# A change to a kernel

A Trainium2 kernel in Tile for eight cores. Each change is traced through the code before it is run; then its result is given, and at the end why.

## The reference

~~~python
import numpy as np
import jax
import jax.numpy as jnp
def _softmax(x, axis=-1):
    return jax.nn.softmax(x, axis=axis)
def _gelu(x):
    return jax.nn.gelu(x, approximate=True)
def _silu(x):
    return jax.nn.silu(x)
def _sigmoid(x):
    return jax.nn.sigmoid(x)
def _layernorm(x, axis=-1, eps=1e-05):
    m = jnp.mean(x, axis=axis, keepdims=True)
    v = jnp.var(x, axis=axis, keepdims=True)
    return (x - m) / jnp.sqrt(v + eps)
def _scatter_add(tgt, idx, src, axis=0):
    return tgt.at[idx].add(src)
def _segment_sum(src, seg, n):
    return jax.ops.segment_sum(src, seg, n)
kernel_name = 'mk_adaln_d1_jaxref_r4_a2eb44'
def setup_float32(seed: int=0):
    np.random.seed(seed)
    _w = jnp.asarray
    def _L0_attn_setup():
        import jax, jax.numpy as jnp
        import numpy as np
        D_MODEL = 256
        N_HEADS = 16
        HEAD_DIM = D_MODEL // N_HEADS
        LORA_RANK = 16
        LORA_SCALING = 1.0 / LORA_RANK
        def lora_linear(x, w, a, b):
            return x @ w.T + LORA_SCALING * (x @ a.T @ b.T)
        key = jax.random.key(0)
        ks = jax.random.split(key, 14)
        B, S = (4, 512)
        def w(k, shape, scale=0.02):
            return jax.random.normal(k, shape, dtype=jnp.float32) * scale
        inp = {'x': jax.random.normal(ks[0], (B, S, D_MODEL), dtype=jnp.float32), 'wq': w(ks[1], (D_MODEL, D_MODEL)), 'aq': w(ks[2], (LORA_RANK, D_MODEL)), 'bq': w(ks[3], (D_MODEL, LORA_RANK)), 'wk': w(ks[4], (D_MODEL, D_MODEL)), 'ak': w(ks[5], (LORA_RANK, D_MODEL)), 'bk': w(ks[6], (D_MODEL, LORA_RANK)), 'wv': w(ks[7], (D_MODEL, D_MODEL)), 'av': w(ks[8], (LORA_RANK, D_MODEL)), 'bv': w(ks[9], (D_MODEL, LORA_RANK)), 'wo': w(ks[10], (D_MODEL, D_MODEL)), 'ao': w(ks[11], (LORA_RANK, D_MODEL)), 'bo': w(ks[12], (D_MODEL, LORA_RANK))}
        return inp
    _L0_attn_in = _L0_attn_setup()
    def _L0_ffn_setup():
        import jax, jax.numpy as jnp
        import numpy as np
        TOP_K = 2
        key = jax.random.key(0)
        ks = jax.random.split(key, 7)
        B_, S, D, F, E, R = (2, 512, 256, 1024, 4, 4)
        x = jax.random.normal(ks[0], (B_, S, D), dtype=jnp.float32)
        Wg = jax.random.normal(ks[1], (E, D), dtype=jnp.float32) * (1.0 / np.sqrt(D))
        bg = jnp.zeros((E,), dtype=jnp.float32)
        Wi = jax.random.normal(ks[2], (F, D), dtype=jnp.float32) * (1.0 / np.sqrt(D))
        Wo = jax.random.normal(ks[3], (D, F), dtype=jnp.float32) * (1.0 / np.sqrt(F))
        A = jax.random.normal(ks[4], (E, R, D), dtype=jnp.float32) * (1.0 / np.sqrt(D))
        Bm = jax.random.normal(ks[5], (E, F, R), dtype=jnp.float32) * 0.01
        return {'x': x, 'Wg': Wg, 'bg': bg, 'Wi': Wi, 'Wo': Wo, 'A': A, 'B': Bm}
    _L0_ffn_in = _L0_ffn_setup()
    _L0_c = _w((lambda *s: np.random.randn(*s).astype(np.float32) * 0.05)(8, 256))
    _L0_wmod = _w((lambda *s: np.random.randn(*s).astype(np.float32) * 0.05)(256, 6 * 256) * 256 ** (-0.5))
    _d = {'L0_attn_x': _L0_attn_in['x'], 'L0_attn_wq': _L0_attn_in['wq'], 'L0_attn_aq': _L0_attn_in['aq'], 'L0_attn_bq': _L0_attn_in['bq'], 'L0_attn_wk': _L0_attn_in['wk'], 'L0_attn_ak': _L0_attn_in['ak'], 'L0_attn_bk': _L0_attn_in['bk'], 'L0_attn_wv': _L0_attn_in['wv'], 'L0_attn_av': _L0_attn_in['av'], 'L0_attn_bv': _L0_attn_in['bv'], 'L0_attn_wo': _L0_attn_in['wo'], 'L0_attn_ao': _L0_attn_in['ao'], 'L0_attn_bo': _L0_attn_in['bo'], 'L0_ffn_Wg': _L0_ffn_in['Wg'], 'L0_ffn_bg': _L0_ffn_in['bg'], 'L0_ffn_Wi': _L0_ffn_in['Wi'], 'L0_ffn_Wo': _L0_ffn_in['Wo'], 'L0_ffn_A': _L0_ffn_in['A'], 'L0_ffn_B': _L0_ffn_in['B'], 'L0_c': _L0_c, 'L0_wmod': _L0_wmod}
    _x0 = _d['L0_attn_x']
    _d['L0_attn_x'] = jax.random.normal(jax.random.fold_in(jax.random.key(0), 1), (8, 1024, 256), dtype=_x0.dtype)
    del _x0
    return _d
def reference_float32(L0_attn_x, L0_attn_wq, L0_attn_aq, L0_attn_bq, L0_attn_wk, L0_attn_ak, L0_attn_bk, L0_attn_wv, L0_attn_av, L0_attn_bv, L0_attn_wo, L0_attn_ao, L0_attn_bo, L0_ffn_Wg, L0_ffn_bg, L0_ffn_Wi, L0_ffn_Wo, L0_ffn_A, L0_ffn_B, L0_c, L0_wmod):
    def _L0_attn_ref(x, wq, aq, bq, wk, ak, bk, wv, av, bv, wo, ao, bo):
        import jax, jax.numpy as jnp
        import numpy as np
        D_MODEL = 256
        N_HEADS = 16
        HEAD_DIM = D_MODEL // N_HEADS
        LORA_RANK = 16
        LORA_SCALING = 1.0 / LORA_RANK
        def lora_linear(x, w, a, b):
            return x @ w.T + LORA_SCALING * (x @ a.T @ b.T)
        B, S, _ = x.shape
        def split_heads(t):
            return t.reshape(B, S, N_HEADS, HEAD_DIM).transpose(0, 2, 1, 3)
        q = split_heads(lora_linear(x, wq, aq, bq))
        k = split_heads(lora_linear(x, wk, ak, bk))
        v = split_heads(lora_linear(x, wv, av, bv))
        scores = jnp.einsum('bhqd,bhkd->bhqk', q, k) / jnp.sqrt(jnp.float32(HEAD_DIM))
        causal = jnp.tril(jnp.ones((S, S), dtype=bool))
        scores = jnp.where(causal, scores, -jnp.inf)
        attn = jax.nn.softmax(scores, axis=-1)
        ctx = jnp.einsum('bhqk,bhkd->bhqd', attn, v)
        ctx = ctx.transpose(0, 2, 1, 3).reshape(B, S, D_MODEL)
        return lora_linear(ctx, wo, ao, bo)
    def _L0_ffn_ref(x, Wg, bg, Wi, Wo, A, B):
        import jax, jax.numpy as jnp
        import numpy as np
        TOP_K = 2
        E = Wg.shape[0]
        logits = jnp.einsum('bsd,ed->bse', x, Wg) + bg
        scores = jax.nn.softmax(logits, axis=-1)
        topv, topi = jax.lax.top_k(scores, TOP_K)
        w = jnp.sum(jax.nn.one_hot(topi, E, dtype=x.dtype) * topv[..., None], axis=-2)
        base = jnp.einsum('bsd,fd->bsf', x, Wi)
        lora_low = jnp.einsum('bsd,erd->bser', x, A)
        lora = jnp.einsum('bser,efr->bsef', lora_low, B)
        h = jax.nn.relu(base[:, :, None, :] + lora)
        expert_out = jnp.einsum('bsef,df->bsed', h, Wo)
        out = jnp.einsum('bse,bsed->bsd', w, expert_out)
        return out
    x = L0_attn_x
    mod = (_silu(L0_c) @ L0_wmod).reshape(L0_c.shape[0], 6, 1, -1)
    sa, ca, ga, sb, cb, gb = (mod[:, 0], mod[:, 1], mod[:, 2], mod[:, 3], mod[:, 4], mod[:, 5])
    ga = (2 * (ga >= 0) - 1) * jnp.maximum(jnp.abs(ga), 0.25)
    gb = (2 * (gb >= 0) - 1) * jnp.maximum(jnp.abs(gb), 0.25)
    h = _layernorm(x, axis=-1) * (1 + ca) + sa
    x = x + ga * _L0_attn_ref(h, L0_attn_wq, L0_attn_aq, L0_attn_bq, L0_attn_wk, L0_attn_ak, L0_attn_bk, L0_attn_wv, L0_attn_av, L0_attn_bv, L0_attn_wo, L0_attn_ao, L0_attn_bo)
    h = _layernorm(x, axis=-1) * (1 + cb) + sb
    x = x + gb * _L0_ffn_ref(h, L0_ffn_Wg, L0_ffn_bg, L0_ffn_Wi, L0_ffn_Wo, L0_ffn_A, L0_ffn_B)
    return x
_drawn_inputs = setup_float32
def setup_float32(seed=0):
    import zlib
    import numpy as np
    out = dict(_drawn_inputs(seed))
    spreads = {'L0_ffn_bg': (0.0, 0.8)}
    factors = {'L0_attn_wq': 8.0,
     'L0_attn_aq': 8.0,
     'L0_attn_bq': 8.0,
     'L0_attn_wk': 8.0,
     'L0_attn_ak': 8.0,
     'L0_attn_bk': 8.0,
     'L0_attn_wv': 8.0,
     'L0_attn_av': 8.0,
     'L0_attn_bv': 8.0,
     'L0_attn_wo': 8.0,
     'L0_attn_ao': 8.0,
     'L0_attn_bo': 8.0,
     'L0_ffn_Wg': 3.341,
     'L0_ffn_A': 8.0,
     'L0_ffn_B': 8.0}
    for name, (base, spread) in spreads.items():
        noise = np.random.default_rng([zlib.crc32(name.encode()), seed]).standard_normal(out[name].shape)
        drawn = base * np.exp(spread * noise) if base else spread * noise
        out[name] = jnp.asarray(drawn.astype(out[name].dtype))
    for name, factor in factors.items():
        out[name] = (out[name] * factor).astype(out[name].dtype)
    return out
def setup_inputs():
    return {k: jnp.asarray(v).astype(jnp.bfloat16) for k, v in setup_float32(0).items()}
def reference(**inputs):
    out = reference_float32(**{k: v.astype(jnp.float32) for k, v in inputs.items()})
    return jax.tree.map(lambda v: v.astype(jnp.bfloat16), out)
~~~

## The kernel

This version passes the check below. Parts that the changes do not touch are left out, as marked.

~~~python
import concourse.bass as bass
from concourse import mybir
BF = mybir.dt.bfloat16
F32 = mybir.dt.float32
ALU = mybir.AluOpType
AF = mybir.ActivationFunctionType
AX = mybir.AxisListType
PSUM = bass.MemoryType.PSUM
CW = 256
ORDER = (1, 2, 0, 3)
FIN = [(2, 3), (4, 5), (0, 1), (6,), (7,)]
SHIFT = 24.0
HIGH = 100.0
LOW = 46.0
LAG = 2
def input_shard_spec():
    b = ("core_a", "core_b", "hbm")
    return {"L0_attn_x": (b, None, None), "L0_c": (b, None)}
def kernel(tc, ins, outs):
    nc = tc.nc
    out = outs[0]
    x = ins["L0_attn_x"]
    ctxs = []
    def pool(*a, **k):
        p = tc.tile_pool(*a, **k)
        ctxs.append(p)
        return p.__enter__()
    cst = pool(name="cst", bufs=1)
# ... lines 29 to 34 left out
    def width(o):
        n = 1
        for d in o.shape[1:]:
            n *= d
        return n
    def mm(o, **k):
        pe_cols[0] += width(o)
        return nc.tensor.matmul(o, **k)
    def tr(o, i, idn):
        pe_cols[0] += width(o)
        return nc.tensor.transpose(o, i, idn)
    xs = big.tile([128, 8, 256], BF, name="xs")
    def ldx(a, b):
        nc.sync.dma_start(out=xs[:, a:b, :], in_=x[:, a * 128:b * 128].rearrange("o (t p) d -> p (o t) d", p=128))
    c2 = cst.tile([2, 128], BF, name="c2")
    wmod = big.tile([128, 2, 1536], BF, name="wmod")
    wsrc = ins["L0_wmod"].rearrange("(k p) n -> p k n", p=128)
    wraw = {n: big.tile([128, 2, 256], BF, name="w" + n) for n in "qkvo"}
    Aall = cst.tile([128, 256], BF, name="Aall")
    Ball = cst.tile([128, 2, 4, 32], BF, name="Ball")
    warm = cst.tile([1, 8], F32, name="warm")
    ones = cst.tile([128, 512], BF, name="ones")
    ident = cst.tile([128, 128], BF, name="ident")
    zer = cst.tile([128, 240], BF, name="zer")
# ... lines 59 to 63 left out
    nc.gpsimd.affine_select(out=ident[:], in_=ones[:, 0:128], compare_op=ALU.is_equal, fill=0.0, base=0,
                            pattern=[[-1, 128]], channel_multiplier=1)
    def lda(n, eng):
        i = "qkvo".index(n)
        eng.dma_start(out=Aall[32 * i:32 * i + 16, :], in_=ins["L0_attn_a" + n][:, :])
    def ldb(n, eng):
        i = "qkvo".index(n)
        eng.dma_start(out=Ball[:, :, i, 0:16], in_=ins["L0_attn_b" + n].rearrange("(t p) r -> p t r", p=128))
    def ldw(n):
        nc.sync.dma_start(out=wraw[n][:], in_=ins["L0_attn_w" + n].rearrange("(t p) d -> p t d", p=128))
# ... lines 74 to 92 left out
    WiS = big.tile([128, 8, 256], BF, name="WiS")
    nc.sync.dma_start(out=WiS[:], in_=ins["L0_ffn_Wi"].rearrange("(p j) d -> p j d", j=8))
    WoS = big.tile([128, 2, 1024], BF, name="WoS")
    nc.sync.dma_start(out=WoS[:], in_=ins["L0_ffn_Wo"].rearrange("(t p) f -> p t f", p=128))
    GA = cst.tile([128, 256], BF, name="GA")
    nc.gpsimd.memset(GA[:], 0.0)
    nc.sync.dma_start(out=GA[0:4, :], in_=ins["L0_ffn_Wg"][:, :])
    nc.sync.dma_start(out=GA[4:20, :], in_=ins["L0_ffn_A"].rearrange("e r d -> (e r) d"))
    Bf = cst.tile([128, 4, 8, 4], BF, name="Bf")
    nc.sync.dma_start(out=Bf[:], in_=ins["L0_ffn_B"].rearrange("e (p j) r -> p e j r", j=8))
    bgb = cst.tile([128, 4], BF, name="bgb")
    nc.sync.dma_start(out=bgb[:], in_=ins["L0_ffn_bg"][:].partition_broadcast(128))
    pj = cst.tile([128, 4], F32, name="pj")
    pmask = cst.tile([128, 2], F32, name="pmask")
    nc.gpsimd.memset(pj[:], 1.0)
    nc.gpsimd.affine_select(out=pj[:], in_=pj[:], pattern=[[-32, 4]], compare_op=ALU.is_ge, fill=0.0, base=0,
                            channel_multiplier=1)
    nc.gpsimd.affine_select(out=pj[:], in_=pj[:], pattern=[[32, 4]], compare_op=ALU.is_ge, fill=0.0, base=15,
                            channel_multiplier=-1)
    nc.vector.tensor_reduce(pmask[:, 0:1], pj[:], AX.X, ALU.add)
    nc.vector.tensor_scalar(pmask[:, 1:2], pmask[:, 0:1], -1.0, 1.0, ALU.mult, ALU.add)
    inj = cst.tile([128, 2], F32, name="inj")
    ij = cst.tile([128, 2, 4], F32, name="ij")
    nc.gpsimd.memset(ij[:], 1.0)
    nc.gpsimd.affine_select(out=ij[:], in_=ij[:], pattern=[[16, 2], [-32, 4]], compare_op=ALU.is_equal, fill=0.0, base=-16,
                            channel_multiplier=1)
    nc.vector.tensor_reduce(inj[:], ij[:], AX.X, ALU.add)
    injq = cst.tile([128, 2], F32, name="injq")
    nc.vector.tensor_scalar(injq[:], inj[:], -4.0 * SHIFT, None, ALU.mult)
    notinj = cst.tile([128, 2], F32, name="notinj")
    nc.vector.tensor_scalar(notinj[:], inj[:], -1.0, 1.0, ALU.mult, ALU.add)
    bo = cst.tile([128, 2, 16], BF, name="bo")
    nc.gpsimd.memset(bo[:], 1.0)
    nc.gpsimd.affine_select(out=bo[:], in_=bo[:], pattern=[[128, 2], [-16, 16]], compare_op=ALU.is_ge, fill=0.0, base=0,
                            channel_multiplier=1)
    nc.gpsimd.affine_select(out=bo[:], in_=bo[:], pattern=[[-128, 2], [16, 16]], compare_op=ALU.is_ge, fill=0.0, base=15,
                            channel_multiplier=-1)
    neg = cst.tile([128, 128], BF, name="neg")
    nc.gpsimd.memset(neg[:], -1e30)
    nc.gpsimd.affine_select(out=neg[:], in_=neg[:], pattern=[[1, 128]], compare_op=ALU.is_ge, fill=0.0, base=-1,
                            channel_multiplier=-1)
    mn = cst.tile([128, 2, 2, 128], BF, name="mn")
    nc.gpsimd.memset(mn[:], 0.0)
    thr = cst.tile([128, 4, 4], F32, name="thr")
    nc.vector.memset(thr[:], 1.2e-38)
    for e in range(1, 4):
        nc.vector.memset(thr[:, e, 0:e], 0.0)
    mhalf = cst.tile([128, 2], F32, name="mhalf")
    nc.vector.memset(mhalf[:], -0.5)
    Vc = [big.tile([128, 2, 16, 17], BF, name=f"V{c}") for c in range(4)]
    lo_t = [cst.tile([128, len(f), 128], BF, name=f"lo{i}") for i, f in enumerate(FIN)]
    Bp2 = [cst.tile([128, 8, 128], BF, name=f"Bp2{i}") for i in range(2)]
    sT = cst.tile([128, 2, 2], BF, name="sT")
    def mk_silu():
        th = cst.tile([2, 128], F32, name="th")
        nc.scalar.activation(th[:], c2[:], AF.Tanh, scale=0.5)
        sl = cst.tile([2, 128], F32, name="sl")
        nc.vector.scalar_tensor_tensor(sl[:], th[:], 1.0, c2[:], ALU.add, ALU.mult)
        sl2 = cst.tile([2, 2, 128], BF, name="sl2")
        nc.vector.tensor_scalar(sl2[:, 0, :], sl[:], 0.5, None, ALU.mult)
        nc.vector.scalar_tensor_tensor(sl2[:, 1, :], sl[:], 0.5, sl2[:, 0, :], ALU.mult, ALU.subtract)
        sT_ps = ps_a.tile([128, 4], BF, name="sT_ps", tag="a")
        for hl in range(2):
            tr(sT_ps[:, 2 * hl:2 * hl + 2], sl2[:, hl, :], ident[0:2, 0:2])
        nc.vector.tensor_copy(sT[:], sT_ps[:].rearrange("p (a b) -> p a b", a=2))
    modc = cst.tile([128, 8], F32, name="modc")
    def mod_cols(first, col0):
        ps = ps_a.tile([128, 4], F32, name="modps", tag="a")
        for jj in range(2):
            for dt in range(2):
                for k in range(2):
                    for hl in range(2):
                        mm(ps[:, 2 * jj + dt:2 * jj + dt + 1],
                                         lhsT=wmod[:, k, (first + jj) * 256 + dt * 128:(first + jj) * 256 + dt * 128 + 128],
                                         rhs=sT[:, hl, k:k + 1], start=(k + hl == 0), stop=(k + hl == 2))
        nc.vector.tensor_copy(modc[:, col0:col0 + 2], ps[:, 0:2])
        nc.vector.tensor_scalar(modc[:, col0 + 2:col0 + 4], ps[:, 2:4], 1.0, None, ALU.add)
    hT = big.tile([128, 2, 1024], BF, name="hT")
    h2T = big.tile([128, 2, 1024], BF, name="h2T")
    x2 = big.tile([128, 8, 256], F32, name="x2")
    def ln_stats(src, ts):
        n = len(ts)
        mv = wk_.tile([128, 2, 2], F32, name="mv", bufs=4)
        for i, t in enumerate(ts):
            st = wk_.tile([128, 6], F32, name="st", bufs=4)
            nc.vector.bn_stats(st[:], src[:, t, :])
            nc.vector.bn_aggr(mv[:, i, :], st[:])
        ve = wk_.tile([128, 2], F32, name="ve", bufs=4)
        nc.gpsimd.tensor_scalar(ve[:, 0:n], mv[:, 0:n, 1], 1.0, 1e-5, ALU.mult, ALU.add)
        rs = wk_.tile([128, 2], F32, name="rs", bufs=4)
        nc.gpsimd.tensor_tensor(rs[:, 0:n], ve[:, 0:n], mhalf[:, 0:n], ALU.pow)
        return mv, rs
    def ln_norm(src, ts, mv, rs):
        xn = wk_.tile([128, 2, 256], BF, name="xn", bufs=4)
        for i, t in enumerate(ts):
            nc.vector.tensor_scalar(xn[:, i, :], src[:, t, :], mv[:, i, 0:1], rs[:, i:i + 1], ALU.subtract, ALU.mult)
        return xn
    def ln_tr(xn, ts, dst, mcol, act=False):
        n = len(ts)
        if act:
            pst = [ps_a.tile([128, 256], BF, name="lnps", tag="a") for _ in range(2)]
        else:
            ps = ps_a.tile([128, 2, 256], BF, name="lnps", tag="a")
            pst = [ps[:, dt] for dt in range(2)]
        for dt in range(2):
            for i in range(n):
                tr(pst[dt][:, i * 128:(i + 1) * 128], xn[:, i, dt * 128:(dt + 1) * 128], ident[:])
        for dt in range(2):
            sc, bi = modc[:, mcol + 2 + dt:mcol + 3 + dt], modc[:, mcol + dt:mcol + dt + 1]
            o = dst[:, dt, ts[0] * 128:(ts[-1] + 1) * 128]
            if act and dt == 1:
                nc.scalar.activation(o, pst[dt][:, 0:128 * n], AF.Identity, scale=sc, bias=bi)
            else:
                nc.vector.tensor_scalar(o, pst[dt][:, 0:128 * n], sc, bi, ALU.mult, ALU.add)
    Bt = cst.tile([128, 256], BF, name="Bt")
    WT = {}
    def mk_bt(lo, hi):
        bt_ps = ps_a.tile([128, 256], BF, name="bt_ps", tag="a")
        for ot in range(2):
            tr(bt_ps[lo:hi, ot * 128:(ot + 1) * 128],
                                Ball[:, ot, lo // 32:hi // 32].rearrange("p a b -> p (a b)"), ident[:])
        nc.scalar.mul(Bt[lo:hi], bt_ps[lo:hi], 1.0 / 16.0)
    def mkw(n):
        i = "qkvo".index(n)
        ps = ps_a.tile([128, 2, 256], F32, name="wps", tag="a")
        for dt in range(2):
            for ot in range(2):
                mm(ps[:, dt, ot * 128:(ot + 1) * 128], lhsT=wraw[n][:, ot, dt * 128:(dt + 1) * 128],
                                 rhs=ident[:], start=(dt + ot == 0), stop=False)
        for dt in range(2):
            mm(ps[:, dt, :], lhsT=Aall[32 * i:32 * i + 16, dt * 128:(dt + 1) * 128],
                             rhs=Bt[32 * i:32 * i + 16, :], start=False, stop=(dt == 1))
        WT[n] = big.tile([128, 2, 256], BF, name="WT" + n)
        return ps
    kX01 = [big.tile([128, 2, 512], BF, name=f"kX01{i}") for i in range(2)]
    kXc = {c: [big.tile([128, 2, 256], BF, name=f"kX{c}{i}") for i in range(2)] for c in (2, 3)}
    qXc = [[big.tile([128, 2, 256], BF, name=f"qX{c}{i}") for i in range(2)] for c in range(4)]
    def kx(par, kb):
        if kb < 4:
            return kX01[par][:, :, kb * 128:(kb + 1) * 128]
        return kXc[kb // 2][par][:, :, (kb % 2) * 128:(kb % 2 + 1) * 128]
    def qx(par, t):
        return qXc[t // 2][par][:, :, (t % 2) * 128:(t % 2 + 1) * 128]
    def proj_mm(p, n, mt, cols):
        for k in range(2):
            mm(p, lhsT=WT[n][:, k, mt * 128:(mt + 1) * 128], rhs=hT[:, k, cols], start=(k == 0), stop=(k == 1))
    def proj_v(c, act=False):
        p = ps_a.tile([128, 2, 256], F32, name="vp", tag="a")
        for mt in range(2):
            for k in range(2):
                mm(p[:, mt, :], lhsT=hT[:, k, c * CW + mt * 128:c * CW + (mt + 1) * 128],
                   rhs=WT["v"][:, k, :], start=(k == 0), stop=(k == 1))
        o, i = Vc[c][:, :, :, 0:16], p[:].rearrange("p t (h d) -> p t h d", d=16)
        if act:
            nc.scalar.copy(o, i)
        else:
            nc.vector.tensor_copy(o, i)
    def split(dst, src, ic):
        for par in range(2):
            nc.vector.tensor_scalar(dst[par][:], src[:], pmask[:, par:par + 1], ic[:, par:par + 1], ALU.mult, ALU.add)
    def proj_f(n, c):
        p = ps_a.tile([128, 2, 256], F32, name=n + "p", tag="a")
        for mt in range(2):
            proj_mm(p[:, mt, :], n, mt, slice(c * CW, (c + 1) * CW))
        f = wk_.tile([128, 2, 256], BF, name=n + "f")
        nc.vector.tensor_copy(f[:], p[:])
        return f
    def g_exact(t):
        mx = wk_.tile([128, 4, 4], F32, name="mx")
        for kb in [t] + list(range(t)):
            for jp in (0, 2):
                ps = [ps_a.tile([128, 4, 128], F32, name="Sn", tag="a") for _ in range(2)]
                if kb == t:
                    for p in ps:
                        mm(p[:], lhsT=ident[:], rhs=neg[:].unsqueeze(1).to_broadcast([128, 4, 128]), start=True, stop=False,
                           skip_group_check=True)
                for mt in range(2):
                    for par in range(2):
                        for j in (jp, jp + 1):
                            r = slice(32 * j, 32 * j + 32)
                            nc.tensor.matmul(ps[j - jp][:, 2 * mt + par, :], lhsT=qx(par, t)[r, mt, :],
                                             rhs=kx(par, kb)[r, mt, :], start=(kb != t), stop=True, skip_group_check=True)
                for j in (jp, jp + 1):
                    if kb == t:
                        nc.vector.tensor_reduce(mx[:, j, :], ps[j - jp][:], AX.X, ALU.max)
                    else:
                        m2 = wk_.tile([128, 4], F32, name="m2")
                        nc.vector.tensor_reduce(m2[:], ps[j - jp][:], AX.X, ALU.max)
                        nc.vector.tensor_tensor(mx[:, j, :], mx[:, j, :], m2[:], ALU.max)
                yield
        set_nat(mx)
        yield
        set_rows(t, ps_a.tile([128, 2, 2, 128], BF, name="mnT", tag="a"))
        yield
    def set_nat(mx):
        for par in range(2):
            o = mn[:, par].rearrange("p m (j r) -> p m j r", r=32)[:, :, :, 16 * (1 - par)]
            nc.vector.tensor_scalar(o, mx[:].rearrange("p j (m r) -> p m j r", r=2)[:, :, :, par], 4.0 * SHIFT, -1.0,
                                    ALU.add, ALU.mult)
    def set_rows(t, ps):
        for par in range(2):
            for mt in range(2):
                tr(ps[:, par, mt, :], mn[:, par, mt, :], ident[:])
        for par in range(2):
            nc.vector.scalar_tensor_tensor(qx(par, t), qx(par, t), notinj[:, par:par + 1], ps[:, par], ALU.mult, ALU.add)
    def exact_fallback(t, banks):
        mx = wk_.tile([128, 4, 4], F32, name="mx")
        n = (t + 1) * 128
        for j in range(4):
            r = slice(32 * j, 32 * j + 32)
            for i in range(4):
                mt, par = divmod(i, 2)
                for b, k0 in enumerate(range(0, n, 512)):
                    ps, k1 = banks[b], min(n, k0 + 512)
                    for s0, tl in ((0, kX01), (512, kXc[2]), (768, kXc[3])):
                        a, e = max(k0, s0), min(k1, s0 + tl[0].shape[2])
                        if a < e:
                            nc.tensor.matmul(ps[:, a - k0:e - k0], lhsT=qx(par, t)[r, mt, :], rhs=tl[par][r, mt, a - s0:e - s0],
                                             start=True, stop=(e < n), skip_group_check=True)
                    if k1 == n:
                        nc.tensor.matmul(ps[:, n - 128 - k0:n - k0], lhsT=ident[:], rhs=neg[:], start=False, stop=True,
                                         skip_group_check=True)
                    if b == 0:
                        nc.vector.tensor_reduce(mx[:, j, i:i + 1], ps[:, 0:k1 - k0], AX.X, ALU.max)
                    else:
                        m2 = wk_.tile([128, 4], F32, name="m2")
                        nc.vector.tensor_reduce(m2[:, 0:1], ps[:, 0:k1 - k0], AX.X, ALU.max)
                        nc.vector.tensor_tensor(mx[:, j, i:i + 1], mx[:, j, i:i + 1], m2[:, 0:1], ALU.max)
        set_nat(mx)
        set_rows(t, banks[2])
    kmx = cst.tile([16, 1], F32, name="kmx")
    kbs = cst.tile([16, 1], F32, name="kbs")
    flg = {c: cst.tile([1, 1], mybir.dt.int32, name=f"flg{c}") for c in (1, 2, 3)}
    def flag(c, qm):
        kc = wk_.tile([16, 1], F32, name="kc")
        nc.vector.scalar_tensor_tensor(kc[:], kmx[:], 1.0 / (16.0 * HIGH * HIGH), kbs[:], ALU.mult, ALU.max)
        vi = wk_.tile([16, 1], BF, name="vi")
        nc.vector.tensor_scalar(vi[:], qm, kc[:], 1.0, ALU.mult, ALU.is_ge)
        return vi
    def flag_mm(c, vi):
        ps = ps_a.tile([1, 1], F32, name="vps", tag="a")
        mm(ps[:], lhsT=vi[:], rhs=ones[0:16, 0:1], start=True, stop=True)
        nc.vector.tensor_copy(flg[c][:], ps[:])
    def guard(c):
        rv = nc.values_load(flg[c][0:1, 0:1], min_val=0, max_val=16)
        banks = [ps_a.tile([128, 512], F32, name="Sn", tag="a") for _ in range(2)]
        banks.append(ps_a.tile([128, 2, 2, 128], BF, name="mnT", tag="a"))
        with tc.If(rv > 0):
            for t in (2 * c, 2 * c + 1):
                exact_fallback(t, banks)
    def g_proj(c):
        ts = (2 * c, 2 * c + 1)
        mv, rs = ln_stats(xs, ts)
        yield
        yield
        xn = ln_norm(xs, ts, mv, rs)
        yield
        ln_tr(xn, ts, hT, 0)
        yield
        kf = proj_f("k", c)
        sk = wk_.tile([128, 2, 256], BF, name="sk")
        nc.gpsimd.tensor_tensor(sk[:], kf[:], kf[:], ALU.mult)
        yield
        split(kXc[c], kf, inj)
        qf = proj_f("q", c)
        sq = wk_.tile([128, 2, 256], BF, name="sq")
        nc.gpsimd.tensor_tensor(sq[:], qf[:], qf[:], ALU.mult)
        yield
        split(qXc[c], qf, injq)
        proj_v(c)
        yield
        yield
        ps = ps_a.tile([16, 2, 256], F32, name="nps", tag="a")
        for i, f in enumerate((sk, sq)):
            for mt in range(2):
                mm(ps[:, i, :], lhsT=bo[:, mt, :], rhs=f[:, mt, :], start=(mt == 0), stop=(mt == 1))
        nm = wk_.tile([16, 2], F32, name="nm")
        nc.vector.tensor_reduce(nm[:], ps[:], AX.X, ALU.max)
        nc.vector.tensor_tensor(kmx[:], kmx[:], nm[:, 0:1], ALU.max)
        vi = flag(c, nm[:, 1:2])
        yield
        yield
        flag_mm(c, vi)
        yield
        yield
    quads = []
    for c in ORDER:
        for t in (2 * c, 2 * c + 1):
            order = [t] + list(range(t))
            for n, kb in enumerate(order):
                quads.append((t, kb, n == 0, n == len(order) - 1))
    Sx, Px, cns, cxs = {}, {}, {}, [None]
    def q_scores(u):
        t, kb, first, last = quads[u]
        Sx[u] = [ps_a.tile([128, 2, 2, 128], F32, name="S", tag="a") for _ in range(4)]
        for jp in (0, 2):
            for mt in range(2):
                for par in range(2):
                    for j in (jp, jp + 1):
                        r = slice(32 * j, 32 * j + 32)
                        nc.tensor.matmul(Sx[u][j][:, mt, par, :], lhsT=kx(par, kb)[r, mt, :],
                                         rhs=qx(par, t)[r, mt, :], start=True, stop=True)
    def q_exp(u):
        t, kb, first, last = quads[u]
        S = Sx.pop(u)
        Px[u] = []
        for j in range(4):
            P = pp.tile([128, 4, 128], BF, name="P")
            Px[u].append(P)
            nc.scalar.activation(P[:], S[j][:].rearrange("p m r q -> p (m r) q"), AF.Exp, scale=0.25)
            if kb == t:
                nc.gpsimd.affine_select(out=P[:], in_=P[:], pattern=[[0, 4], [1, 128]],
                                        compare_op=ALU.is_ge, fill=0.0, base=0, channel_multiplier=-1)
    def q_pv(u):
        t, kb, first, last = quads[u]
        Ps = Px.pop(u)
        if first:
            cxs[0] = ps_c.tile([128, 512], F32, name="cx")
        cx = cxs[0][:, 0:272].rearrange("p (j m r e) -> p j m r e", j=4, m=2, r=2)
        for j in range(4):
            for m in range(2):
                for par in range(2):
                    i = 2 * m + par
                    nc.tensor.matmul(cx[:, j, m, par, :], lhsT=Ps[j][:, i, :], rhs=Vc[kb // 2][:, kb % 2, 8 * m + 2 * j + par, :],
                                     start=(first and j + i == 0), stop=(last and j + i == 6), skip_group_check=True)
        if last:
            rc = wk_.tile([128, 4, 2, 2], F32, name="rc")
            nc.vector.reciprocal(rc[:], cx[:, :, :, :, 16])
            cn = cns[t] = wk_.tile([128, 2, 4, 2, 16], BF, name="cn", bufs=4)
            for m in range(2):
                nc.vector.tensor_tensor(cn[:, m], cx[:, :, m, :, 0:16],
                                        rc[:, :, m].unsqueeze(3).to_broadcast([128, 4, 2, 16]), ALU.mult)
            for i, f in enumerate(FIN):
                if f[-1] == t:
                    gens.append(g_finish(i))
    gsb = cst.tile([128, 2, 256], F32, name="gsb")
    WiT = big.tile([128, 2, 8, 128], BF, name="WiT")
    WoT = big.tile([128, 8, 256], BF, name="WoT")
    GAT = cst.tile([128, 2, 20], BF, name="GAT")
    BT = [big.tile([128, 8, 128], BF, name=f"BT{i}") for i in range(2)]
# ... lines 433 to 435 left out
    def g_prep():
        mod_cols(3, 4)
        srep = cst.tile([128, 2, 2, 128], BF, name="srep")
        nc.gpsimd.tensor_copy(srep[:], sT[:].unsqueeze(3).to_broadcast([128, 2, 2, 128]))
        yield
        yield
        graw = cst.tile([128, 512], F32, name="graw")
        for i, j in enumerate((2, 5)):
            gp = ps_a.tile([128, 256], F32, name="gp", tag="a")
            for k in range(2):
                for hl in range(2):
                    mm(gp[:], lhsT=srep[:, hl, k, :], rhs=wmod[:, k, j * 256:(j + 1) * 256],
                       start=(k + hl == 0), stop=(k + hl == 2))
            nc.vector.tensor_copy(graw[:, i * 256:(i + 1) * 256], gp[:])
            yield
        gm = cst.tile([128, 512], F32, name="gm")
        sg = cst.tile([128, 512], F32, name="sg")
        nc.vector.tensor_scalar(sg[:], graw[:], 0.0, 2.0, ALU.is_ge, ALU.mult)
        nc.vector.scalar_tensor_tensor(gm[:], graw[:], -1.0, graw[:], ALU.mult, ALU.max)
        nc.vector.tensor_scalar(gm[:], gm[:], 0.25, None, ALU.max)
        nc.vector.scalar_tensor_tensor(gsb[:].rearrange("p a b -> p (a b)"), sg[:], -1.0, gm[:], ALU.add, ALU.mult)
        yield
        ps = mkw("o")
        nc.vector.tensor_tensor(WT["o"][:], ps[:], gsb[:, 0:1, :].to_broadcast([128, 2, 256]), ALU.mult)
        done.add("out")
        yield
        for k in range(2):
            ps = ps_a.tile([128, 8, 128], BF, name="wips", tag="a")
            for j in range(8):
                tr(ps[:, j, :], WiS[:, j, k * 128:(k + 1) * 128], ident[:])
            nc.vector.tensor_copy(WiT[:, k], ps[:])
            yield
        ps = ps_a.tile([128, 2, 128], BF, name="gaps", tag="a")
        for k in range(2):
            tr(ps[:, k, :], GA[:, k * 128:(k + 1) * 128], ident[:])
        nc.vector.tensor_copy(GAT[:], ps[:, :, 0:20])
        Bs = Bf[:].rearrange("p e j r -> p j e r")
        v4 = lambda i, o0: Bp2[i][:, :, o0:o0 + 16].rearrange("p j (e r) -> p j e r", r=4)
        nc.gpsimd.tensor_copy(v4(0, 0), Bs)
        nc.gpsimd.tensor_copy(v4(1, 16), Bs)
        nc.gpsimd.tensor_scalar(v4(1, 0), Bs, -1.0, None, ALU.mult)
        yield
        for jh in range(2):
            ps = ps_a.tile([128, 4, 256], BF, name="wops", tag="a")
            for j in range(4):
                for t in range(2):
                    src = WoS[:, t, :].rearrange("p (q j) -> p j q", j=8)[:, jh * 4 + j, :]
                    tr(ps[:, j, t * 128:(t + 1) * 128], src, ident[:])
            nc.vector.tensor_tensor(WoT[:, jh * 4:(jh + 1) * 4, :], ps[:], gsb[:, 1:2, :].to_broadcast([128, 4, 256]), ALU.mult)
            yield
        for i in range(2):
            ps = ps_a.tile([128, 8, 128], BF, name="btps", tag="a")
            for j in range(8):
                tr(ps[:, j, :], Bp2[i][:, j, :], ident[:])
            nc.vector.tensor_copy(BT[i][:], ps[:])
            yield
        done.add("ffn")
    every = [big.tile([128, 8, 256 * len(f)], BF, name=f"ev{i}") for i, f in enumerate(FIN)]
    obs = [big.tile([128, len(f), 256], BF, name=f"ob{i}") for i, f in enumerate(FIN)]
    def dummy(n, w=512):
        d = ps_a.tile([128, 512], F32, name="warmup", tag="a")
        for _ in range(n):
            mm(d[:, 0:w], lhsT=ones[:, 0:128], rhs=ones[:, 0:w], start=True, stop=True)
    def g_finish(fi):
        ts = FIN[fi]
        n = len(ts)
        W = 128 * n
# ... lines 503 to 510 left out
        cT = wk_.tile([128, 2, 256], BF, name="cT")
        ps2 = ps_a.tile([128, 2, 2, 128], BF, name="cps2", tag="a")
        for i, t in enumerate(ts):
            for k in range(2):
                tr(ps2[:, k, i, :], cns[t][:, k].rearrange("p j r d -> p (j r d)"), ident[:])
        nc.vector.tensor_copy(cT[:, :, 0:W], ps2[:, :, 0:n].rearrange("p k t q -> p k (t q)"))
        if tail:
            dummy(2)
        yield
        op = ps_a.tile([128, 2, 256], F32, name="op", tag="a")
# ... lines 521 to 538 left out
        rp = ps_a.tile([128, 2, 20], F32, name="rp", tag="a")
# ... lines 540 to 544 left out
        def f_base(ps, b):
            for f in range(nf):
                for k in range(2):
                    mm(ps[:, f, :], lhsT=WiT[:, k, nf * b + f, :], rhs=h2T[:, k, hs],
                                     start=(f + k == 0), stop=False)
        def f_lora(ps, b, s):
            for f in range(nf):
                mm(ps[:, f, :], lhsT=BT[s][:, nf * b + f, :], rhs=lT[:, 0:W], start=False,
                                 stop=(f == nf - 1), skip_group_check=(s == 1))
        if tail:
            St = [ps_a.tile([128, nf, W], F32, name="Sf", tag="a") for _ in range(2)]
# ... lines 556 to 559 left out
        R = wk_.tile([128, 2, 20], F32, name="R", bufs=3)
        L = wk_.tile([128, 2, 4], F32, name="L")
# ... lines 562 to 564 left out
        D = wk_.tile([128, 2, 4, 4], F32, name="D")
        nc.vector.tensor_tensor(D[:, 0:n], Ln.unsqueeze(2).to_broadcast([128, n, 4, 4]),
                                Ln.unsqueeze(3).to_broadcast([128, n, 4, 4]), ALU.subtract)
        m1 = wk_.tile([128, 2], F32, name="m1")
        nc.vector.tensor_reduce(m1[:, 0:n], Ln, AX.X, ALU.max)
        nc.vector.tensor_tensor(D[:, 0:n], D[:, 0:n], thr[:].unsqueeze(1).to_broadcast([128, n, 4, 4]), ALU.is_ge)
        d = wk_.tile([128, 2, 4], F32, name="d")
        nc.vector.tensor_tensor(d[:, 0:n], Ln, m1[:, 0:n].unsqueeze(2).to_broadcast(sh), ALU.subtract)
        rank = wk_.tile([128, 2, 4], F32, name="rank")
        nc.vector.tensor_reduce(rank[:, 0:n], D[:, 0:n], AX.X, ALU.add)
        ex = wk_.tile([128, 2, 2, 4], F32, name="ex")
# ... lines 576 to 587 left out
        lps = ps_a.tile([128, 2, 128], BF, name="lps", tag="a")
        for i in range(n):
            tr(lps[:, i, :], lo[:, i, :], ident[:])
        lT = wk_.tile([128, 256], BF, name="lT")
        nc.vector.tensor_copy(lT[:, 0:W], lps[:, 0:n].rearrange("p t q -> p (t q)"))
        nc.vector.scalar_tensor_tensor(ex[:, 1, 0:n], rank[:, 0:n], 1.0, ex[:, 0, 0:n], ALU.is_equal, ALU.mult)
        zr = wk_.tile([128, 2, 2], F32, name="zr", bufs=3)
        nc.vector.tensor_reduce(zr[:, :, 0:n], ex[:, :, 0:n], AX.X, ALU.add)
        w = wk_.tile([128, 2, 2], F32, name="w", bufs=3)
# ... lines 597 to 599 left out
        else:
            rrep = wk_.tile([128, 2, 128], BF, name="rrep")
# ... lines 602 to 604 left out
            rb_ps = ps_a.tile([128, 256], F32, name="rb_ps", tag="a")
            for i in range(n):
                mm(rb_ps[:, i * 128:(i + 1) * 128], lhsT=rrep[:, i, :], rhs=ident[:], start=True, stop=True)
            rb = wk_.tile([128, 256], BF, name="rb")
            nc.vector.tensor_copy(rb[:, 0:W], rb_ps[:, 0:W])
            rbb = rb[:, 0:W].unsqueeze(1).to_broadcast([128, nf, W])
        rr = [wk_.tile([128, 8, W], BF, name=f"rr{s}{n}") for s in range(2)]
        if not tail:
# ... lines 613 to 616 left out
            for b in range(8 // nf):
                while half[0]:
                    yield
                ps = ps_a.tile([128, nf, W], F32, name="fps", tag="a")
# ... lines 621 to 630 left out
            po = ps_a.tile([128, 2, 256], F32, name="po", tag="a")
# ... lines 632 to 640 left out
        else:
# ... lines 642 to 649 left out
            for i in range(n):
                pos = []
                for s in range(2):
                    po = ps_a.tile([128, 256], F32, name="po", tag="a")
# ... lines 654 to 657 left out
                tm = wk_.tile([128, 256], F32, name="tm")
# ... lines 659 to 662 left out
    E = mybir.EngineType
    with tc.collective(replica_groups=[list(range(8))], shared_outs=[e[:] for e in every], sems=len(FIN)) as cc:
        with tc.manual_schedule(engines={E.PE, E.Activation, E.DVE, E.Pool}):
# ... lines 666 to 681 left out
            pst = [ps_a.tile([128, 512], BF, name="lnps", tag="a") for _ in range(2)]
# ... lines 683 to 689 left out
            hs_ps = ps_a.tile([128, 2], F32, name="hs_ps", tag="a")
# ... lines 691 to 694 left out
            kp = [ps_a.tile([128, 512], F32, name="kp", tag="a") for _ in range(2)]
            for mt in range(2):
                proj_mm(kp[mt][:], "k", mt, slice(0, 512))
            qp = [ps_a.tile([128, 256], F32, name="qp", tag="a") for _ in range(2)]
            for mt in range(2):
                proj_mm(qp[mt][:], "q", mt, slice(256, 512))
            sk0 = cst.tile([128, 2, 512], BF, name="sk0")
            sq0 = cst.tile([128, 2, 256], BF, name="sq0")
            hb = cst.tile([128, 2], F32, name="hb")
            nc.vector.scalar_tensor_tensor(hb[:], hs_ps[:], 1.0 / 256.0, modc[:, 2:4], ALU.mult, ALU.mult)
            hbb = cst.tile([128, 2], BF, name="hbb")
# ... lines 706 to 709 left out
            kb_ps = ps_a.tile([128, 2], F32, name="kb_ps", tag="a")
            for mt in range(2):
                for k in range(2):
                    mm(kb_ps[:, mt:mt + 1], lhsT=WT["k"][:, k, mt * 128:(mt + 1) * 128], rhs=hbb[:, k:k + 1],
                       start=(k == 0), stop=(k == 1))
            skb = cst.tile([128, 2], BF, name="skb")
            nc.scalar.activation(skb[:], kb_ps[:], AF.Square)
            nps = ps_a.tile([16, 512], F32, name="nps", tag="a")
            for mt in range(2):
                mm(nps[:], lhsT=bo[:, mt, :], rhs=sk0[:, mt, :], start=(mt == 0), stop=(mt == 1))
            npq = ps_a.tile([16, 257], F32, name="npq", tag="a")
            for mt in range(2):
                mm(npq[:, 0:256], lhsT=bo[:, mt, :], rhs=sq0[:, mt, :], start=(mt == 0), stop=(mt == 1))
            for mt in range(2):
                mm(npq[:, 256:257], lhsT=bo[:, mt, :], rhs=skb[:, mt:mt + 1], start=(mt == 0), stop=(mt == 1))
            for par in range(2):
                nc.scalar.activation(kX01[par][:, 1, :], kp[1][:], AF.Identity, scale=pmask[:, par:par + 1],
                                     bias=inj[:, par:par + 1])
            nc.vector.tensor_reduce(kmx[:], nps[:], AX.X, ALU.max)
            qm = cst.tile([16, 1], F32, name="qm")
            nc.vector.tensor_reduce(qm[:], npq[:, 0:256], AX.X, ALU.max)
            nc.vector.tensor_scalar(kbs[:], npq[:, 256:257], 1.0 / (16.0 * LOW * LOW), None, ALU.mult)
            vi = flag(1, qm[:])
            for par in range(2):
                nc.vector.tensor_scalar(kX01[par][:, 0, :], kp[0][:], pmask[:, par:par + 1], inj[:, par:par + 1],
                                        ALU.mult, ALU.add)
                nc.scalar.activation(qXc[1][par][:, 1, :], qp[1][:], AF.Identity, scale=pmask[:, par:par + 1],
                                     bias=injq[:, par:par + 1])
                if par == 0:
                    flag_mm(1, vi)
            for par in range(2):
                nc.vector.tensor_scalar(qXc[1][par][:, 0, :], qp[0][:], pmask[:, par:par + 1], injq[:, par:par + 1],
                                        ALU.mult, ALU.add)
            psv = mkw("v")
            nc.scalar.copy(WT["v"][:], psv[:])
            dummy(2)
            guard(1)
# ... lines 747 to 753 left out
            for c in range(4):
                nc.gpsimd.memset(Vc[c][:, :, :, 16:17], 1.0)
            dummy(2)
            q_scores(2)
            for i in range(2):
                nc.gpsimd.memset(Bp2[i][:], 0.0)
            for i in range(len(FIN)):
                nc.gpsimd.memset(lo_t[i][:], 0.0)
            def phase():
                for e in list(gens):
                    try:
                        next(e)
                    except StopIteration:
                        gens.remove(e)
            def g_zero():
                qf = proj_f("q", 0)
                yield
                yield
                split(qXc[0], qf, injq)
                for t in (0, 1):
                    yield from g_exact(t)
            pjg = {2: g_proj(2), 0: g_zero(), 3: g_proj(3)}
            gens += [pjg[2], g_prep()]
            first_q = {c: min(i for i, q in enumerate(quads) if q[0] // 2 == c) for c in ORDER}
            PAD = 1900
            for u in range(2, len(quads) + LAG):
                pe_cols[0] = 0
                if u < len(quads):
                    q_exp(u)
                phase()
                for c in ORDER[1:]:
# ... lines 785 to 799 left out
                while u < len(quads) and pe_cols[0] < PAD and not quads[u - LAG][3]:
                    mm(cxs[0][:, 272:512], lhsT=ones[:, 0:128], rhs=zer[:], start=False, stop=False, skip_group_check=True)
            while gens:
                phase()
# ... lines 804 to 808 left out
    for p in reversed(ctxs):
        p.__exit__(None, None, None)
~~~

## The check

Each version is built for the chip and then run in the instruction-level simulator with its race detector on. The run must end, and the outputs must be finite and agree with the reference within bounds. A version can fail by a data race, a semaphore race, a deadlock, NaN or inf, wrong values, a read of memory that it has not written, or a refusal by the build. The simulator fills memory that was never written with NaN and refuses most reads of bytes that still belong to an earlier tile. Tile gives a tile its slot at its first write; tiles of one tag take their slots in the order in which the code first writes them, while other ready work may be reordered; a deadlock over slots is found when the kernel is built.

## Change 1, to the kernel above

~~~diff
--- before.py
+++ after.py
@@ -131,6 +131,10 @@
     nc.gpsimd.memset(neg[:], -1e30)
     nc.gpsimd.affine_select(out=neg[:], in_=neg[:], pattern=[[1, 128]], compare_op=ALU.is_ge, fill=0.0, base=-1,
                             channel_multiplier=-1)
+    negT = cst.tile([128, 128], BF, name="negT")
+    nc.gpsimd.memset(negT[:], -1e30)
+    nc.gpsimd.affine_select(out=negT[:], in_=negT[:], pattern=[[-1, 128]], compare_op=ALU.is_ge, fill=0.0, base=-1,
+                            channel_multiplier=1)
     mn = cst.tile([128, 2, 2, 128], BF, name="mn")
     nc.gpsimd.memset(mn[:], 0.0)
     thr = cst.tile([128, 4, 4], F32, name="thr")
@@ -247,9 +251,9 @@
             nc.scalar.copy(o, i)
         else:
             nc.vector.tensor_copy(o, i)
-    def split(dst, src, ic):
+    def split(dst, src, ic, eng):
         for par in range(2):
-            nc.vector.tensor_scalar(dst[par][:], src[:], pmask[:, par:par + 1], ic[:, par:par + 1], ALU.mult, ALU.add)
+            eng.tensor_scalar(dst[par][:], src[:], pmask[:, par:par + 1], ic[:, par:par + 1], ALU.mult, ALU.add)
     def proj_f(n, c):
         p = ps_a.tile([128, 2, 256], F32, name=n + "p", tag="a")
         for mt in range(2):
@@ -353,12 +357,12 @@
         sk = wk_.tile([128, 2, 256], BF, name="sk")
         nc.gpsimd.tensor_tensor(sk[:], kf[:], kf[:], ALU.mult)
         yield
-        split(kXc[c], kf, inj)
+        split(kXc[c], kf, inj, nc.vector)
         qf = proj_f("q", c)
         sq = wk_.tile([128, 2, 256], BF, name="sq")
         nc.gpsimd.tensor_tensor(sq[:], qf[:], qf[:], ALU.mult)
         yield
-        split(qXc[c], qf, injq)
+        split(qXc[c], qf, injq, nc.gpsimd)
         proj_v(c)
         yield
         yield
@@ -391,7 +395,12 @@
                     for j in (jp, jp + 1):
                         r = slice(32 * j, 32 * j + 32)
                         nc.tensor.matmul(Sx[u][j][:, mt, par, :], lhsT=kx(par, kb)[r, mt, :],
-                                         rhs=qx(par, t)[r, mt, :], start=True, stop=True)
+                                         rhs=qx(par, t)[r, mt, :], start=(kb != t or mt + par == 0), stop=(kb != t),
+                                         skip_group_check=True)
+        if kb == t:
+            for j in range(4):
+                mm(Sx[u][j][:].rearrange("p m r q -> p (m r) q"), lhsT=ident[:],
+                   rhs=negT[:].unsqueeze(1).to_broadcast([128, 4, 128]), start=False, stop=True, skip_group_check=True)
     def q_exp(u):
         t, kb, first, last = quads[u]
         S = Sx.pop(u)
@@ -400,9 +409,6 @@
             P = pp.tile([128, 4, 128], BF, name="P")
             Px[u].append(P)
             nc.scalar.activation(P[:], S[j][:].rearrange("p m r q -> p (m r) q"), AF.Exp, scale=0.25)
-            if kb == t:
-                nc.gpsimd.affine_select(out=P[:], in_=P[:], pattern=[[0, 4], [1, 128]],
-                                        compare_op=ALU.is_ge, fill=0.0, base=0, channel_multiplier=-1)
     def q_pv(u):
         t, kb, first, last = quads[u]
         Ps = Px.pop(u)
@@ -446,15 +452,20 @@
                 for hl in range(2):
                     mm(gp[:], lhsT=srep[:, hl, k, :], rhs=wmod[:, k, j * 256:(j + 1) * 256],
                        start=(k + hl == 0), stop=(k + hl == 2))
-            nc.vector.tensor_copy(graw[:, i * 256:(i + 1) * 256], gp[:])
-            yield
+            nc.scalar.copy(graw[:, i * 256:(i + 1) * 256], gp[:])
+            yield
+        yield
         gm = cst.tile([128, 512], F32, name="gm")
         sg = cst.tile([128, 512], F32, name="sg")
-        nc.vector.tensor_scalar(sg[:], graw[:], 0.0, 2.0, ALU.is_ge, ALU.mult)
-        nc.vector.scalar_tensor_tensor(gm[:], graw[:], -1.0, graw[:], ALU.mult, ALU.max)
-        nc.vector.tensor_scalar(gm[:], gm[:], 0.25, None, ALU.max)
-        nc.vector.scalar_tensor_tensor(gsb[:].rearrange("p a b -> p (a b)"), sg[:], -1.0, gm[:], ALU.add, ALU.mult)
-        yield
+        ga_ = gsb[:].rearrange("p a b -> p (a b)")
+        nc.gpsimd.tensor_scalar(gm[:], graw[:], 0.25, None, ALU.max)
+        nc.gpsimd.tensor_scalar(sg[:], graw[:], 0.0, None, ALU.is_ge)
+        nc.gpsimd.tensor_scalar(ga_, graw[:], -0.25, None, ALU.min)
+        nc.gpsimd.tensor_tensor(gm[:], gm[:], ga_, ALU.subtract)
+        nc.gpsimd.tensor_tensor(gm[:], gm[:], sg[:], ALU.mult)
+        nc.gpsimd.tensor_tensor(ga_, ga_, gm[:], ALU.add)
+        for _ in range(4):
+            yield
         ps = mkw("o")
         nc.vector.tensor_tensor(WT["o"][:], ps[:], gsb[:, 0:1, :].to_broadcast([128, 2, 256]), ALU.mult)
         done.add("out")
@@ -769,7 +780,7 @@
                 qf = proj_f("q", 0)
                 yield
                 yield
-                split(qXc[0], qf, injq)
+                split(qXc[0], qf, injq, nc.gpsimd)
                 for t in (0, 1):
                     yield from g_exact(t)
             pjg = {2: g_proj(2), 0: g_zero(), 3: g_proj(3)}
~~~

### Trace

1. The hunks in order.
 - `negT`: new [128,128] BF constant in `cst`, 256 bytes per partition, made on Pool.
 - `split`: gains `eng`, which issues the two `tensor_scalar` instructions.
 - `g_proj`: the key split stays on Vector; the query split (`qXc[c]`, from `qf`) goes to Pool.
 - `q_scores`: start/stop flags change on diagonal blocks, and four mask matmuls are added, one per S bank (tag "a").
 - `q_exp`: the Pool `affine_select` on P goes.
 - `g_prep`: the `gp` copy moves to ScalarE, the gate arithmetic to Pool in a new form over `gm`, `sg` and `gsb`, and yields are added.
 - `g_zero`: the query split of chunk 0 goes to Pool.

2. Is the mask the right triangle? In `q_scores`, `lhsT=kx` and `rhs=qx`, so S has key on partitions and query on columns. `negT` keeps -1e30 where p - q - 1 >= 0: key 1, query 0 gives 0 and is masked; key 5, query 5 gives -1 and becomes 0.0; key 127, query 126 is masked. The removed select kept P where q - p >= 0, which is the complement. `ident` as lhsT makes the product equal `negT`, broadcast over the four (m, r) groups. -1e30 is finite in bf16, and 0 × -1e30 is zero, so no NaN arises. After `scale=0.25` a masked score is about -2.5e29 and exp gives 0. The mask is equivalent.

3. Do the changed flags lose a partial result? An S tile is 2·2·128 fp32 = 2048 bytes, one bank for each j. On a diagonal, bank 0 first receives (mt,par) = (0,0) with start=True. The Trainium skill's PSUM page says this clears the written bits over the bank and the written quadrants; 128 output partitions cover all four. Blocks (0,1), (1,0) and (1,1) come with start=False, find clear bits and overwrite their own 128 columns. The mask matmul then finds all 512 columns set and adds. Banks 1, 2 and 3 each see their own (0,0) first, because j is the innermost loop. Off the diagonal, `kb != t` makes start and stop true as before. No bank has two starts on a diagonal, and nothing accumulates onto stale data.

4. Can the full-array mask matmul collide with a 32-row tile in its bank? A bank j receives narrow writes only from row tile j, and then one write that uses all 128 rows, hence that same row tile too. The Trainium skill's TensorE page states that matmuls start and end in program order, and a matmul needing every row group has no disjoint row group to run beside the narrow one. ScalarE reads each S only after the accesses Tile tracks, the last being the mask. This is one engine writing, then another reading through a dependency. The suspicion closes.

5. Does something now read P too early, or unmasked? `q_pv` reads P after the `activation` that writes all 4·128 columns. The removed Pool instruction was an in-place writer of P; Tile's RAW tracking now points at ScalarE. Diagonal `q_exp` calls follow `q_scores` of the same u. The first calls, u = 0 and 1, lie in lines left out, but they use these same functions. `negT` is made before the scheduled region, so it has its writer before its first read.

6. Is the Pool form of `split` legal? `src` is the SBUF tile `qf`, not the PSUM tile `p`; `pmask`, `injq` and the destinations are SBUF, and the two pointer scalars are both F32. No PSUM operand reaches Pool. Every printed call, two in `g_proj` and one in `g_zero`, passes four arguments. `qf` is also read by the Pool multiply into `sq`; two reads do not conflict. In `g_exact`, `set_rows` rewrites `qx` on Vector after the Pool write and the PE reads; those are tracked WAW and WAR edges.

7. Is the gate value unchanged? With g = 0.1: gm = 0.25, sg = 1, ga_ = -0.25; gm becomes 0.5, times 1, and ga_ ends 0.25. With g = -0.1: sg = 0, so ga_ stays -0.25. With g = 0 the result is 0.25, as the reference gives. With g = 2: 2.25 - 0.25 = 2. With g = -3: -3. Rounding is of fp32 size. `graw` is fully written by two ScalarE copies of 256 columns, and `gp` reaches Pool only through it. The Pool chain works on the same partitions throughout, so no core reads another core's share.

8. Does `gp` on ScalarE hold a PSUM slot in a cycle? The copy stands behind `q_exp(u)` in ScalarE order, and that waits on `q_scores(u)`, issued on the PE earlier. `gp` is filled and copied before the yield. No later first write is needed for its release.

9. Do the extra yields break slot order? Counting phases, two to each u from u = 2: `gp` is made in phases 3 and 4; phase 5 is empty; the gates come in phase 6 and yield in 6 to 9; `mkw("o")` comes in phase 10, where it was 6. So "out" moves from u = 4 to u = 6, and "ffn" from u = 8 to u = 10. `g_finish(0)` is queued when t = 3 ends at u = 6+2 = 8. `cn` has 4 slots; the tiles of t = 2, 3, 4, 5 fill them, and the fifth, t = 0, is written at u = 18+2 = 20. If `g_finish(0)` waits only for "out" before `cT`, its reads of `cns[2]` and `cns[3]` are issued by about u = 9, before the fifth.

10. Later, `g_finish(1)` is queued at u = 19 and `g_finish(2)` at u = 22, as before. Tiles such as `R` and `zr` have three buffers; the default count of `wk_` and the waits in `g_finish` are left out. The generators keep their order. The printed lines show no tile whose last read falls behind a third writer, but a slot deadlock remains the open risk.

11. Four masks add 4·512 = 2048 to `pe_cols`, above PAD = 1900. The filler loop may then issue nothing; its columns 272 to 511 of `cx` are read by no printed line. That changes timing only.

12. No step reached a failure. The riskiest new access is the accumulating mask matmul into a bank whose other blocks start with start=False. It is closed by `start=(kb != t or mt + par == 0)` and by the PE's program order. The forecast is a pass, with residual doubt on slot order after the delayed "out" and "ffn".

Verdict before the run: it passes the check (chance of passing: 80 in 100).

### Result

The version passed the check.

## Why change 1 passed

A near version gave wrong values:

~~~text
AssertionError: relative error 6.539310e-01 > 2e-2
assert 0.6539309976760967 < 0.02
~~~

From that version to this one:

~~~diff
--- before.py
+++ after.py
@@ -396,5 +396,6 @@
                         r = slice(32 * j, 32 * j + 32)
                         nc.tensor.matmul(Sx[u][j][:, mt, par, :], lhsT=kx(par, kb)[r, mt, :],
-                                         rhs=qx(par, t)[r, mt, :], start=True, stop=(kb != t), skip_group_check=True)
+                                         rhs=qx(par, t)[r, mt, :], start=(kb != t or mt + par == 0), stop=(kb != t),
+                                         skip_group_check=True)
         if kb == t:
             for j in range(4):
~~~

The likeliest break was the mask matmul on a diagonal block: it must add `negT` to four score groups that share one bank. By the Trainium skill's PSUM page, a starting matmul clears the written bits of its whole 2 KiB bank in the quadrants it writes, and a later non-starting one adds where the bit is set and overwrites where it is clear. An S tile is 2·2·128 fp32 = 2048 bytes, one bank. With `start=(kb != t or mt + par == 0)`, only group (0,0) clears; the other three find clear bits, overwrite their own 128 columns and set their bits. The mask then adds over all 512 columns.

The near version differs only there: `start=True` on every group. Each later start cleared the bits of the group before it, so after group (1,1) only its own bits were set, and the mask matmul overwrote the other 384 columns with `negT`: 0 where allowed, -1e30 elsewhere. The values stay finite, which fits "relative error 6.539310e-01 > 2e-2". Likely the error is so large because the overwritten groups also lose their shift: `-4.0 * SHIFT` is -96, so after `scale=0.25` the loss of that shift alone lifts kept entries by a factor of e^24 against off-diagonal blocks. That share of the error is not run separately.

On a chip. No chip run of this version is shown, and a pass in the simulator leaves that open.

The trace in hindsight. Step 3 decided it: one clearing start per diagonal bank, then an adding mask over 512 set columns. The recount of step 9 agrees: "out" moves from u = 4 to 6, "ffn" from 8 to 10, `g_finish` is queued at 8, 19 and 22, and the fifth `cn` comes at 20. Step 11's 4·512 = 2048 against 1900 holds too. Steps 9 and 10 rest partly on left-out lines of `g_finish` and the loop, and step 11 assumes that `q_scores` is called there. The pass settles the slot-deadlock doubt of step 10, because the kernel was built and the run ended.

To carry over. When a mask is added by one matmul over several column groups of a PSUM bank, check that only the first matmul into that bank and its quadrants starts, since a later start makes the adding matmul overwrite the earlier groups.
